# A change to a kernel

A Trainium2 kernel in Tile for eight cores. Each change is traced through the code before it is run; then its result is given, and at the end why.

## The inputs

From the reference program:

~~~python
kernel_name = 'mk_adj_resnorm_d2_adj_r2_974245'
_drawn_inputs = setup_float32
def setup_float32(seed: int=0):
    np.random.seed(seed)
    _w = jnp.asarray
    def _rec_inputs():
        import jax
        import jax.numpy as jnp
        _gk = jax.random.key(0)
        x = -0.0005207 + 1.001 * jax.random.normal(jax.random.fold_in(_gk, 1), (8192, 128), jnp.float32)
        _a = jax.random.bernoulli(jax.random.fold_in(_gk, 2), 0.000244141, (8192, 8192))
        _a = jnp.logical_or(_a, jnp.eye(8192, dtype=bool))
        _af = _a.astype(jnp.float32)
        _af = _af * jax.random.uniform(jax.random.fold_in(_gk, 3), (8192, 8192), jnp.float32, 0.05, 1)
        adj = _af
        return (x, adj)
    x, adj = _rec_inputs()
    def _L0_gnn_setup():
        import jax, jax.numpy as jnp
        import numpy as np
        ALPHA = 0.1
        N, F = (8192, 128)
        key = jax.random.key(0)
        k1, k2, k3 = jax.random.split(key, 3)
        x = jax.random.normal(k1, (N, F), dtype=jnp.float32)
        adj = jax.random.uniform(k2, (N, N), dtype=jnp.float32)
        h = jax.random.normal(k3, (N, F), dtype=jnp.float32)
        return {'x': x, 'adj': adj, 'h': h}
    _L0_gnn_all = _L0_gnn_setup()
    _L0_gnn_in = {k: v for k, v in _L0_gnn_all.items() if k in ('h',)}
    del _L0_gnn_all
    def _L1_gnn_setup():
        import jax, jax.numpy as jnp
        import numpy as np
        N = 6144
        F_IN = 128
        F_OUT = 128
        key = jax.random.key(0)
        k1, k2, k3, k4, k5, k6, k7 = jax.random.split(key, 7)
        stdv = 1.0 / np.sqrt(F_OUT)
        return {'feats': jax.random.normal(k1, (N, F_IN), dtype=jnp.float32), 'node_adj': jax.random.normal(k2, (N, N), dtype=jnp.float32), 'edge_adj': jax.random.normal(k3, (N, N), dtype=jnp.float32), 'node_weight': jax.random.uniform(k4, (2 * F_IN, F_OUT), dtype=jnp.float32, minval=-stdv, maxval=stdv), 'node_bias': jax.random.uniform(k5, (F_OUT,), dtype=jnp.float32, minval=-stdv, maxval=stdv), 'edge_weight': jax.random.uniform(k6, (F_IN, F_OUT), dtype=jnp.float32, minval=-stdv, maxval=stdv), 'edge_bias': jax.random.uniform(k7, (F_OUT,), dtype=jnp.float32, minval=-stdv, maxval=stdv)}
    _L1_gnn_all = _L1_gnn_setup()
    _L1_gnn_in = {k: v for k, v in _L1_gnn_all.items() if k in ('node_weight', 'node_bias', 'edge_weight', 'edge_bias')}
    del _L1_gnn_all
    return {'x': x, 'adj': adj, 'L0_gnn_h': _L0_gnn_in['h'], 'L1_gnn_node_weight': _L1_gnn_in['node_weight'], 'L1_gnn_node_bias': _L1_gnn_in['node_bias'], 'L1_gnn_edge_weight': _L1_gnn_in['edge_weight'], 'L1_gnn_edge_bias': _L1_gnn_in['edge_bias']}
def setup_float32(seed=0):
    import zlib
    import numpy as np
    out = dict(_drawn_inputs(seed))
    spreads = {}
    factors = {}
    for name, (base, spread) in spreads.items():
        noise = np.random.default_rng([zlib.crc32(name.encode()), seed]).standard_normal(out[name].shape)
        drawn = base * np.exp(spread * noise) if base else spread * noise
        out[name] = jnp.asarray(drawn.astype(out[name].dtype))
    for name, factor in factors.items():
        out[name] = (out[name] * factor).astype(out[name].dtype)
    return out
def setup_inputs():
    return {k: jnp.asarray(v).astype(jnp.bfloat16) for k, v in setup_float32(0).items()}
~~~

## The kernel

This version passes the check below.

~~~python
import contextlib
import numpy as np
import concourse.bass as bass
from concourse import mybir
from concourse.masks import make_identity
BF = mybir.dt.bfloat16
F32 = mybir.dt.float32
U32 = mybir.dt.uint32
ALU = mybir.AluOpType
ACT = mybir.ActivationFunctionType
ET = mybir.EngineType
GROUP = [list(range(8))]
LP = 32
LW = 2 * LP
IU = [(0, 0, 128), (1, 0, 128), (2, 0, 128), (3, 0, 128 - LP), (3, 128 - LP, 128)]
JU = [[0], [1], [2], [3], [4, 5], [6, 7]]
def input_shard_spec():
    s = ("core_a", "core_b", "hbm")
    return {"adj": (s, None), "L0_gnn_h": (s, None)}
def kernel(tc, ins, outs):
    nc = tc.nc
    x, adj, h = ins["x"], ins["adj"], ins["L0_gnn_h"]
    wn, bn = ins["L1_gnn_node_weight"], ins["L1_gnn_node_bias"]
    we, be = ins["L1_gnn_edge_weight"], ins["L1_gnn_edge_bias"]
    out = outs[0]
    V, S, T, G = nc.vector, nc.scalar, nc.tensor, nc.gpsimd
    pid = nc.sync.partition_id()
    adj_v = adj.rearrange("(g r k) (q m) -> k g q r m", g=4, r=32, k=8, q=4, m=2048)
    x_v = x.rearrange("(p c k) f -> p c (k f)", c=8, p=128, k=8)
    out_v = out.rearrange("(c p k) f -> p c k f", c=8, p=128, k=8)
    with contextlib.ExitStack() as es:
        const = es.enter_context(tc.sbuf_pool(name="const", bufs=1))
        xgp = es.enter_context(tc.sbuf_pool(name="xg", bufs=1))
        work = es.enter_context(tc.sbuf_pool(name="work", bufs=1))
        zps = es.enter_context(tc.psum_pool(name="zp", bufs=2))
        accs = es.enter_context(tc.psum_pool(name="acc", bufs=1))
        sgA = es.enter_context(tc.sbuf_pool(name="sgA", bufs=4))
        raw_stack = contextlib.ExitStack()
        rawp = raw_stack.enter_context(tc.sbuf_pool(name="raw", bufs=1))
        adjT = [const.tile([128, 8, 4, 256, 2], BF, name=f"adjT{u}") for u in range(4)]
        adjT32 = [t[:].rearrange("p c b i e -> p (c b i e)").bitcast(U32).rearrange(
            "p (cb g r) -> p cb g r", cb=32, g=8) for t in adjT]
        xs = xgp.tile([128, 8, 1024], BF, name="xs", offset=0)
        x1l = const.tile([128, 8, 128], BF, name="x1l")
        x1g = [const.tile([128, 8, len(ks), 128], BF, name=f"x1g{u}") for u, ks in enumerate(JU)]
        lh = const.tile([128, 2, 8, 128], BF, name="lh")
        res = const.tile([128, 8, 128], BF, name="res")
        wp_t = const.tile([128, 128], BF, name="wp")
        wn_t = const.tile([128, 128], BF, name="wn")
        we_t = const.tile([128, 128], BF, name="we")
        bias = const.tile([128, 2, 128], BF, name="bias")
        warm = idc = wec = const.tile([128, 128], BF, name="warm")
        sel = const.tile([128, 2, LW], BF, name="sel")
        eps1 = const.tile([128, 1], F32, name="eps1")
        eps2 = const.tile([128, 1], F32, name="eps2")
        id32 = const.tile([128, 128], F32, name="id32")
        idb = const.tile([128, 128], BF, name="idb")
        V.memset(warm[:], 0.0)
        S.preload_act_table_set("natural_log_exp_and_others")
        raws = {}
        SLOT = {(k, g): v for k in range(8) for g, v in enumerate({0: (0, 1, 2, 3), 1: (0, 1, 2, 0), 2: (3, 1, 2, 0)}.get(k, (1, 2, 0, 3)))}
        def load(k, g):
            raw = rawp.tile([128, 2048], BF, name="raw", tag=f"raw{SLOT[k, g]}")
            nc.sync.dma_start(out=raw[:], in_=adj_v[k, g])
            raws[k, g] = raw
        def load_lh(a, b):
            nc.sync.dma_start(out=lh[:, 0, a:b], in_=x[bass.ds(pid * 1024, 1024), :].rearrange("(p k) f -> p k f", k=8)[:, a:b])
            nc.sync.dma_start(out=lh[:, 1, a:b], in_=h.rearrange("(p k) f -> p k f", k=8)[:, a:b])
        def load_x(c):
            nc.sync.dma_start(out=xs[:, c], in_=x_v[:, c])
        G.memset(sel[:], 0.0)
        G.memset(eps1[:], 1e-5 / 0.81)
        G.memset(eps2[:], 1e-5)
        make_identity(nc, id32[:])
        G.tensor_copy(out=idb[:], in_=id32[:])
        for k in range(2):
            G.tensor_copy(out=sel[:, k, k * LP:(k + 1) * LP], in_=id32[:, 128 - LP:128])
        G.tensor_scalar(out=id32[:], in0=id32[:], scalar1=1.0 / 128, scalar2=None, op0=ALU.subtract)
        def residual(E, a):
            t = work.tile([128, 2, 128], F32, name="rt", tag="u")
            E.tensor_scalar(out=t[:], in0=lh[:, 1, a:a + 2], scalar1=0.1 / 0.9, scalar2=None, op0=ALU.mult)
            E.scalar_tensor_tensor(out=res[:, a:a + 2], in0=lh[:, 0, a:a + 2], scalar=1 / 0.9, in1=t[:], op0=ALU.mult, op1=ALU.add)
        def transposes(k, gs=range(4), parts=(32,)):
            u, ki = k // 2, k % 2
            for g in gs:
                r32 = raws[k, g][:].bitcast(U32).rearrange("p (r cb) -> p cb r", r=32, cb=32)
                o = 0
                for n in parts:
                    V.transpose(out=adjT32[u][:, o:o + n, ki * 4 + g], in_=r32[:, o:o + n])
                    o += n
        zt = {}
        def ph1(k):
            u, ki = k // 2, k % 2
            zt[k] = zps.tile([128, 128], F32, name="z")
            for t in range(64):
                c, kk = t // 8, t % 8
                T.matmul(zt[k][:], lhsT=adjT[u][:, c, kk // 2, ki * 128:(ki + 1) * 128, kk % 2],
                         rhs=xs[:, c, kk * 128:(kk + 1) * 128], start=(t == 0), stop=(t == 63 and k > 2))
            if k < 3:
                T.matmul(zt[k][:], lhsT=idb[:], rhs=res[:, k], start=False, stop=True)
        def add_residual(k):
            zs = work.tile([128, 128], F32, name="zs", tag="x2")
            sm = small("sm")
            V.scalar_tensor_tensor(out=zs[:], in0=zt[k][:], scalar=1.0, in1=res[:, k], op0=ALU.mult, op1=ALU.add, accum_out=sm[:])
            zt[k] = zs
            zt[k, "sm"] = sm
        def ph1_part(k, r0, r1):
            u, ki = k // 2, k % 2
            if r0 == 0:
                zt[k, "T"] = zps.tile([128, 128], F32, name="z")
            for t in range(64):
                c, kk = t // 8, t % 8
                T.matmul(zt[k, "T"][:, r0:r1], lhsT=xs[:, c, kk * 128:(kk + 1) * 128],
                         rhs=adjT[u][:, c, kk // 2, ki * 128 + r0:ki * 128 + r1, kk % 2],
                         start=(r0 == 0 and t == 0), stop=False, skip_group_check=True)
            if r1 == 128:
                T.matmul(zt[k, "T"][:], lhsT=res[:, k], rhs=idb[:], start=False, stop=True, skip_group_check=True)
        def ph1_evac(k):
            if k == 1:
                zT = work.tile([128, 1, 128], F32, name="zT", tag="x2")
            else:
                zT = work.tile([128, 2, 128], BF, name="zT", tag="x2")
            S.copy(out=zT[:, 0], in_=zt[k, "T"][:])
            if k == 2:
                V.tensor_tensor(out=zT[:, 1], in0=zt[k, "T"][:], in1=zT[:, 0], op=ALU.subtract)
            zt[k] = zT
        def ph1_turn(k):
            zT = zt[k]
            zt[k] = zps.tile([128, 128], F32, name="z")
            for n in range(k):
                T.matmul(zt[k][:], lhsT=zT[:, n], rhs=(id32 if k == 1 else idc)[:], start=(n == 0), stop=(n == k - 1))
        def small(tag):
            return work.tile([128, 1], F32, name=tag, bufs=2)
        def ln1(k):
            z = zt[k]
            junk = work.tile([128, 128], BF, name="junk")
            nm, sq, lg, rs, nr = (small(t) for t in ("nm", "sq", "lg", "rs", "nr"))
            if (k, "sm") in zt:
                sm = zt[k, "sm"]
            else:
                sm = small("sm")
                S.activation(out=junk[:], in_=z[:], func=ACT.Identity, accum_out=sm[:])
            S.mul(nm[:], sm[:], -1.0 / 128)
            S.activation(out=junk[:], in_=z[:], func=ACT.Square, bias=nm[:], accum_out=sq[:])
            S.activation(out=lg[:], in_=sq[:], func=ACT.Ln, scale=1.0 / 128, bias=eps1[:])
            S.activation(out=rs[:], in_=lg[:], func=ACT.Exp, scale=-0.5)
            S.activation(out=nr[:], in_=nm[:], func=ACT.Copy, scale=rs[:])
            S.activation(out=x1l[:, k], in_=z[:], func=ACT.Identity, scale=rs[:], bias=nr[:])
        def ln1_centred(k):
            z = zt[k]
            junk = work.tile([128, 128], BF, name="junk")
            sq, lg, rs = (small(t) for t in ("sq", "lg", "rs"))
            S.activation(out=junk[:], in_=z[:], func=ACT.Square, accum_out=sq[:])
            S.activation(out=lg[:], in_=sq[:], func=ACT.Ln, scale=1.0 / 128, bias=eps1[:])
            S.activation(out=rs[:], in_=lg[:], func=ACT.Exp, scale=-0.5)
            S.activation(out=x1l[:, k], in_=z[:], func=ACT.Copy, scale=rs[:])
        def exchange(u):
            ks = JU[u]
            with tc.collective(replica_groups=GROUP, shared_outs=[x1g[u][:]], sems=1) as cc:
                (recv,) = cc.sems
                inc = cc.remote_dma_broadcast_einops(x1g[u][:], x1l[:, ks[0]:ks[0] + len(ks)], remote_sem=recv,
                                                     repeat="R (a b) k f -> S (R a) b k f", sizes={"a": 16, "b": 8})
                cc.wait_inc(recv, inc, acquire=[x1g[u][:]])
        def width(i):
            return 2 * (IU[i][2] - IU[i][1])
        acc = {}
        for i in range(4):
            w = width(i)
            a = accs.tile([128, 512], F32, name=f"ps{i}")
            acc[i, "p"], acc[i, "s"] = (a, 0), (a, w)
        a = accs.tile([128, 512], F32, name="e01")
        acc[0, "e"], acc[1, "e"] = (a, 0), (a, 256)
        a = accs.tile([128, 512], F32, name="e2")
        acc[2, "e"] = (a, 0)
        again = {(3, "e"): (acc[0, "e"][0], 0), (4, "p"): (acc[0, "p"][0], 0), (4, "s"): (acc[0, "p"][0], LW),
                 (4, "e"): (acc[2, "p"][0], 0)}
        acc.update(again)
        ed4 = acc[1, "p"][0]
        adjv = [t[:].rearrange("p c b (k i) e -> p c b k i e", k=2) for t in adjT]
        opened = set()
        def warmup(n):
            for _ in range(4 * n):
                T.matmul(acc[3, "p"][0][:, 0:128], lhsT=warm[:], rhs=warm[:], start=True, stop=True)
        def mm(i, nm, off, w, rhs, last):
            a, o = acc[i, nm]
            bank = (id(a), (i, nm) in again)
            st = bank not in opened
            opened.add(bank)
            out_ = a[:, o + off:o + off + rhs.free_size()]
            if len(rhs.shape) == 3:
                out_ = out_.rearrange("p (k i) -> p k i", k=2)
            T.matmul(out_, lhsT=w, rhs=rhs, start=st, stop=last, skip_group_check=True)
        sg = {}
        def span(rows):
            if len(rows) == 3:
                return (rows[0] % 2) * 128 + rows[1], rows[2] - rows[1]
            return (rows[0] % 2) * 128, 128 * len(rows)
        def signs(pool, i, js, c0, cs, ks):
            u, r0, r1 = IU[i]
            e0, n = js[0] % 2, len(js)
            w = span(ks)[1] if ks else width(i)
            pt = pool.tile([128, cs, w, n], BF, name="pt")
            st = pool.tile([128, cs, w, n], BF, name="st")
            sg[i, js, c0, ks] = (pt, st)
            if r1 - r0 == 128:
                o = span(ks)[0] if ks else 0
                blk = adjT[u][:, c0:c0 + cs, js[0] // 2, o:o + w, e0:e0 + n]
                pv, sv = pt[:], st[:]
            else:
                blk = adjv[u][:, c0:c0 + cs, js[0] // 2, :, r0:r1].rearrange("p c k i e -> p c k (i e)")
                pv, sv = (t[:].rearrange("p c (k i) e -> p c k (i e)", k=2) for t in (pt, st))
            V.tensor_scalar(out=pv, in0=blk, scalar1=0.0, scalar2=None, op0=ALU.is_gt)
            V.tensor_scalar(out=sv, in0=blk, scalar1=0.0, scalar2=None, op0=ALU.is_lt)
        done_e = set()
        UJ = {k: (u, k - ks[0]) for u, ks in enumerate(JU) for k in ks}
        def x1w(c, kj):
            u, e = UJ[kj]
            return x1g[u][:, c, e]
        def edge(i, c, kj, ks=None):
            u, r0, r1 = IU[i]
            if ks is None:
                off, rhs = 0, adjv[u][:, c, kj // 2, :, r0:r1, kj % 2]
            else:
                off, w = span(ks)
                rhs = adjT[u][:, c, kj // 2, off:off + w, kj % 2]
            mm(i, "e", off, x1w(c, kj), rhs, kj == 7 and c == 7)
        def edge_blocks(blocks):
            blocks = list(blocks)
            while blocks:
                ki, kj = blocks.pop(0)
                ks = [ki]
                if (ki ^ 1, kj) in blocks:
                    blocks.remove((ki ^ 1, kj))
                    ks = sorted([ki, ki ^ 1])
                for c in range(8):
                    edge(ki // 2, c, kj, ks)
                done_e.update((k, kj) for k in ks)
        def products(i, js, c0, cs, which, rows, only=None, tiles=range(8)):
            for c in range(c0, c0 + cs):
                if c not in tiles:
                    continue
                for e, kj in enumerate(js):
                    if only is not None and kj != only:
                        continue
                    if "e" in which:
                        ks = [k for k in (2 * i, 2 * i + 1) if (k, kj) not in done_e] if i < 3 else None
                        if ks != []:
                            edge(i, c, kj, ks)
                    if "p" in which:
                        pt, st = sg[i, js, c0, rows]
                        o = span(rows)[0] if rows else 0
                        mm(i, "p", o, x1w(c, kj), pt[:, c - c0, :, e], c == 7 and kj == 7)
                        mm(i, "s", o, x1w(c, kj), st[:, c - c0, :, e], c == 7 and kj == 7)
        fin = {}
        def evac_ps(i):
            pb = work.tile([128, width(i)], BF, name=f"pb{i // 4}")
            nb = work.tile([128, width(i)], BF, name=f"nb{i // 4}")
            for t, nm in ((pb, "p"), (nb, "s")):
                a, o = acc[i, nm]
                S.copy(out=t[:], in_=a[:, o:o + width(i)])
            fin[i] = {"p": pb, "n": nb}
        def evac_e(i):
            eb = work.tile([128, width(i)], BF, name=f"eb{i // 4}")
            a, o = acc[i, "e"]
            S.copy(out=eb[:], in_=a[:, o:o + width(i)])
            fin[i]["e"] = eb
        def node_mm(i):
            u_, r0, r1 = IU[i]
            w = r1 - r0
            nd = zps.tile([w, 2, 128], F32, name="z")
            for k in range(2):
                sl = slice(k * w, (k + 1) * w)
                T.matmul(nd[:, k], lhsT=fin[i]["p"][:, sl], rhs=wp_t[:], start=True, stop=False)
                T.matmul(nd[:, k], lhsT=fin[i]["n"][:, sl], rhs=wn_t[:], start=False, stop=True)
            r = work.tile([w, 2, 128], F32, name="r")
            V.tensor_tensor(out=r[:], in0=nd[:], in1=bias[0:w, 0:1].broadcast_to([w, 2, 128]), op=ALU.add)
            V.scalar_tensor_tensor(out=r[:], in0=r[:], scalar=0.0, in1=res[r0:r1, 2 * u_:2 * u_ + 2], op0=ALU.max, op1=ALU.add)
            fin[i]["r"] = r
        def edge_mm(i):
            w = width(i) // 2
            ed = zps.tile([w, 2, 128], F32, name="z")
            for k in range(2):
                T.matmul(ed[:, k], lhsT=fin[i]["e"][:, k * w:(k + 1) * w], rhs=we_t[:], start=True, stop=True)
            fin[i]["ed"] = ed
        def rstd(mv, w, n):
            lg = work.tile([w, n], F32, name="lg2")
            rs = work.tile([w, n], F32, name="rs2")
            S.activation(out=lg[:], in_=mv[:, :, 1], func=ACT.Ln, bias=eps2[0:w])
            S.activation(out=rs[:], in_=lg[:], func=ACT.Exp, scale=-0.5)
            return rs
        def ln2_a(i):
            u_, r0, r1 = IU[i]
            w = r1 - r0
            u = work.tile([w, 2, 128], F32, name="u", tag="u")
            V.tensor_tensor(out=u[:], in0=fin[i]["r"][:], in1=fin[i]["ed"][:], op=ALU.add)
            bst = work.tile([w, 2, 6], F32, name="bst")
            mv = work.tile([w, 2, 2], F32, name="bmv")
            for k in range(2):
                V.bn_stats(out=bst[:, k], in_=u[:, k])
            for k in range(2):
                V.bn_aggr(out=mv[:, k], in_=bst[:, k])
            fin[i]["ln"] = (u, mv, rstd(mv, w, 2))
        def ln2_b(i):
            u, mv, rs = fin[i]["ln"]
            u_, r0, r1 = IU[i]
            x2 = work.tile([r1 - r0, 2, 128], BF, name="x2", tag="x2")
            for k in range(2):
                V.tensor_scalar(out=x2[:, k], in0=u[:, k], scalar1=mv[:, k, 0:1], scalar2=rs[:, k:k + 1],
                                op0=ALU.subtract, op1=ALU.mult)
            gather(i, x2[:], "R p k f -> S p R k f")
        def gather(i, x2, pattern, **kw):
            u_, r0, r1 = IU[i]
            g = gat[r0:r1, :, 2 * u_:2 * u_ + 2]
            with tc.collective(replica_groups=GROUP, shared_outs=[g], sems=1) as cc:
                (recv,) = cc.sems
                inc = cc.remote_dma_broadcast_einops(g, x2, remote_sem=recv, repeat=pattern, **kw)
                cc.wait_inc(recv, inc, acquire=[g])
            nc.sync.dma_start(out=out_v[r0:r1, :, 2 * u_:2 * u_ + 2], in_=g)
        def centre_we():
            bst = work.tile([128, 6], F32, name="bst", tag="bst")
            mv = work.tile([128, 2], F32, name="bmv", tag="bmv")
            V.bn_stats(out=bst[:], in_=we_t[:])
            V.bn_aggr(out=mv[:], in_=bst[:])
            V.tensor_scalar(out=wec[:], in0=we_t[:], scalar1=mv[:, 0:1], scalar2=None, op0=ALU.subtract)
        def last_node():
            ed = ed4[0:LW, 0:128]
            for k in range(2):
                T.matmul(ed, lhsT=sel[:, k], rhs=res[:, 6 + k], start=(k == 0), stop=(k == 1), skip_group_check=True)
            nd = zps.tile([LW, 128], F32, name="z")
            T.matmul(nd[:], lhsT=fin[4]["p"][:], rhs=wp_t[:], start=True, stop=False)
            T.matmul(nd[:], lhsT=fin[4]["n"][:], rhs=wn_t[:], start=False, stop=True)
            r = work.tile([LW, 128], F32, name="r", tag="r")
            r2 = work.tile([LW, 128], F32, name="r2", tag="u")
            rb = work.tile([LW, 128], BF, name="rb", tag="eb0")
            sm = work.tile([LW, 1], F32, name="sm4")
            V.tensor_tensor(out=r[:], in0=nd[:], in1=bias[0:LW, 0], op=ALU.add)
            V.scalar_tensor_tensor(out=r2[:], in0=r[:], scalar=0.0, in1=ed, op0=ALU.max, op1=ALU.add, accum_out=sm[:])
            V.tensor_scalar(out=sm[:], in0=sm[:], scalar1=1.0 / 128, scalar2=None, op0=ALU.mult)
            V.tensor_scalar(out=rb[:], in0=r2[:], scalar1=sm[:], scalar2=None, op0=ALU.subtract)
            fin[4]["r"] = rb
        def last():
            evac_e(4)
            ed = ed4[0:LW, 0:128]
            T.matmul(ed, lhsT=idb[0:LW, 0:LW], rhs=fin[4]["r"][:], start=True, stop=False, skip_group_check=True)
            T.matmul(ed, lhsT=fin[4]["e"][:], rhs=wec[:], start=False, stop=True, skip_group_check=True)
            junk = work.tile([LW, 128], BF, name="junk4", tag="pb0")
            sq, lg, rs = (work.tile([LW, 1], F32, name=t) for t in ("sq4", "lg4", "rs4"))
            S.activation(out=junk[:], in_=ed, func=ACT.Square, accum_out=sq[:])
            S.activation(out=lg[:], in_=sq[:], func=ACT.Ln, scale=1.0 / 128, bias=eps2[0:LW])
            S.activation(out=rs[:], in_=lg[:], func=ACT.Exp, scale=-0.5)
            x2 = work.tile([LW, 128], BF, name="x24", tag="junk")
            S.activation(out=x2[:], in_=ed, func=ACT.Copy, scale=rs[:])
            gather(4, x2[:], "R (k p) f -> S p R k f", sizes={"k": 2, "p": LP})
        fill = {0: [(0, 0)], 1: [(1, 0)], 2: [(0, 1), (1, 1), (2, 0), (2, 1)],
                3: [(3, 0), (3, 1), (0, 2), (1, 2), (2, 2), (3, 2)],
                4: [(4, 0), (4, 1), (0, 3), (1, 3), (2, 3), (3, 3)],
                5: [(5, 0), (5, 1), (4, 2), (5, 2), (4, 3), (5, 3)],
                6: [(0, 4), (1, 4), (0, 5), (1, 5), (2, 4), (3, 4)], 7: [(2, 5), (3, 5)]}
        E0, E1 = (0, (0,), 0, 8, (0,)), (0, (1,), 0, 8, (0,))
        E2, E3 = ([(k // 2, (0, 1), 0, 8, (k, r0, r0 + 64)) for r0 in (0, 64)] for k in (1, 2))
        E4 = [(1, (0, 1), c0, 4, (3,)) for c0 in (0, 4)]
        def edge_half(ki, kj, r0):
            for c in range(8):
                edge(ki // 2, c, kj, (ki, r0, r0 + 64))
            done_e.add((ki, kj))
        def early_signs(*es):
            for i, js, c0, cs, rows in es:
                signs(sgA, i, js, c0, cs, rows)
        def early(*es, only=None, tiles=range(8)):
            for i, js, c0, cs, rows in es:
                products(i, js, c0, cs, "ps", rows, only, tiles)
        steps = []
        steps += [(i, (0, 1), c0, 8, "e", None) for i in (0, 1) for c0 in (0,)]
        for i, w in ((0, "pse"), (1, "pse"), (2, "pse"), (3, "pse"), (4, "ps"), (4, "e")):
            for js in ((0, 1), (2, 3), (4, 5), (6, 7))[i < 2:]:
                cs = 8 if i == 4 else 2
                steps += [(i, js, c0, cs, w, None) for c0 in range(0, 8, cs)]
        need = [s for s in steps if "p" in s[4]]
        st = dict(done=0, signed=0, cur=0)
        pos_of = {s[:3] + s[5:]: n_ for n_, s in enumerate(need)}
        todo = []
        def sign_to(n, pools):
            while st["signed"] < min(n, len(need)):
                signs(pools[st["signed"] % len(pools)], *need[st["signed"]][:4], need[st["signed"]][5])
                st["signed"] += 1
        def run_step(ahead):
            s = steps[st["done"]]
            i, js, c0, cs, w, rows = s
            if "p" in w:
                st["cur"] = pos_of[s[:3] + s[5:]] + 1
            sign_to(st["cur"] + ahead, (sgA, sgB))
            for t in [t for t in todo if t[0] <= st["done"]]:
                todo.remove(t)
                t[1]()
            products(*s)
            st["done"] += 1
            d = st["done"]
            if js[-1] == 7 and c0 + cs == 8:
                if w == "pse":
                    tasks = (0, evac_ps), (0, evac_e), (2, node_mm), (3, edge_mm), (5, ln2_a), (6, ln2_b)
                    if i == 3:
                        tasks = (0, evac_ps), (0, evac_e), (1, node_mm), (2, edge_mm), (3, ln2_a), (3, ln2_b)
                elif w == "ps":
                    tasks = (0, evac_ps), (1, lambda i: last_node())
                else:
                    tasks = ()
                for dt, f in tasks:
                    todo.append((d + dt, lambda f=f, i=i: f(i)))
        with tc.manual_schedule(engines={ET.PE, ET.DVE, ET.Activation, ET.Pool, ET.SP}):
            load_x(0)
            for g in range(4):
                load(0, g)
            for c in range(1, 8):
                if c == 6:
                    load_lh(0, 2)
                load_x(c)
            for k in range(1, 8):
                for g in range(4):
                    load(k, g)
                    if (k, g) == (2, 3):
                        load_lh(2, 4)
                    if (k, g) == (3, 3):
                        load_lh(4, 8)
                if k == 5:
                    nc.sync.dma_start(out=wp_t[:], in_=wn[0:128, :])
                    nc.sync.dma_start(out=wn_t[:], in_=wn[128:256, :])
                    nc.sync.dma_start(out=we_t[:], in_=we[:, :])
                    for n_, v in enumerate((bn, be)):
                        nc.sync.dma_start(out=bias[:, n_], in_=v.rearrange("(o f) -> o f", o=1).broadcast_to([128, 128]))
            warmup(24)
            def after(k):
                (ln1_centred if (k, "T") in zt else ln1)(k)
                for u, ks in enumerate(JU):
                    if ks[-1] == k:
                        exchange(u)
            transposes(0)
            early_signs(E0)
            residual(V, 0)
            ph1(0)
            after(0)
            warmup(5)
            G.tensor_copy(out=idc[:], in_=id32[:])
            transposes(1, (0, 1), (8, 8, 8, 8))
            transposes(1, (2,))
            early_signs(E2[0])
            transposes(1, (3,), (12, 20))
            early_signs(E2[1])
            ph1_part(1, 0, 32)
            ph1_part(1, 32, 64)
            edge_blocks([(0, 0)])
            early(E0)
            edge_half(1, 0, 0)
            early(E2[0], only=0)
            ph1_part(1, 64, 128)
            ph1_evac(1)
            edge_half(1, 0, 64)
            early(E2[1], only=0)
            ph1_turn(1)
            after(1)
            transposes(2, (0,))
            transposes(2, (1,), (8, 8, 16))
            early_signs(E3[0])
            transposes(2, (2,))
            transposes(2, (3,), (4, 4, 8, 16))
            residual(V, 2)
            ph1_part(2, 0, 64)
            edge_half(2, 0, 0)
            early(E3[0], only=0)
            ph1_part(2, 64, 128)
            early_signs(E1)
            ph1_evac(2)
            edge_half(2, 0, 64)
            edge_half(2, 1, 0)
            edge_half(2, 1, 64)
            edge_half(1, 1, 0)
            ph1_turn(2)
            after(2)
            edge_half(1, 1, 64)
            edge_blocks([(0, 1)])
            early(*E2, only=1)
            early(E1)
            transposes(3, (0, 1))
            early_signs(E3[1])
            transposes(3, (2,))
            transposes(3, (3,), (12, 20))
            early(E3[0], only=1)
            early(E3[1])
            for k in range(3, 8):
                if k in (4, 6):
                    residual(V, k)
                ph1(k)
                if k < 7:
                    transposes(k + 1, (0,))
                    if k == 3:
                        early_signs(E4[0])
                    transposes(k + 1, (1,))
                else:
                    centre_we()
                    sign_to(2, (sgA,))
                add_residual(k)
                if k < 7:
                    if k == 3:
                        early_signs(E4[1])
                    transposes(k + 1, (2,))
                    transposes(k + 1, (3,), (12, 20))
                after(k)
                edge_blocks(fill.get(k, ()))
                if k == 3:
                    early(*E4)
            for k in range(8):
                G.tensor_tensor(out=res[:, k], in0=x1l[:, k], in1=bias[:, 1], op=ALU.add)
            gat = xgp.tile([128, 8, 8, 128], BF, name="gat", offset=0)
            raw_stack.close()
            sgB = es.enter_context(tc.sbuf_pool(name="sgB", bufs=4, reuse_waits="tile"))
            while st["done"] < len(steps):
                run_step(5)
            for t in todo:
                t[1]()
            last()
~~~

## The check

Each version is built for the chip and then run in the instruction-level simulator with its race detector on. The run must end, and the outputs must be finite and agree with the reference within bounds. A version can fail by a data race, a semaphore race, a deadlock, NaN or inf, wrong values, a read of memory that it has not written, or a refusal by the build. The simulator fills memory that was never written with NaN and refuses most reads of bytes that still belong to an earlier tile. Tile gives a tile its slot at its first write; tiles of one tag take their slots in the order in which the code first writes them, while other ready work may be reordered; a deadlock over slots is found when the kernel is built.

## Change 1, to the kernel above

~~~diff
--- before.py
+++ after.py
@@ -344,12 +344,11 @@
             T.matmul(ed, lhsT=idb[0:LW, 0:LW], rhs=fin[4]["r"][:], start=True, stop=False, skip_group_check=True)
             T.matmul(ed, lhsT=fin[4]["e"][:], rhs=wec[:], start=False, stop=True, skip_group_check=True)
             junk = work.tile([LW, 128], BF, name="junk4", tag="pb0")
-            sq, lg, rs = (work.tile([LW, 1], F32, name=t) for t in ("sq4", "lg4", "rs4"))
+            sq, rs = (work.tile([LW, 1], F32, name=t) for t in ("sq4", "rs4"))
             S.activation(out=junk[:], in_=ed, func=ACT.Square, accum_out=sq[:])
-            S.activation(out=lg[:], in_=sq[:], func=ACT.Ln, scale=1.0 / 128, bias=eps2[0:LW])
-            S.activation(out=rs[:], in_=lg[:], func=ACT.Exp, scale=-0.5)
+            G.tensor_scalar(out=rs[:], in0=sq[:], scalar1=128 * 1e-5, scalar2=-0.5, op0=ALU.add, op1=ALU.pow)
             x2 = work.tile([LW, 128], BF, name="x24", tag="junk")
-            S.activation(out=x2[:], in_=ed, func=ACT.Copy, scale=rs[:])
+            V.tensor_scalar(out=x2[:], in0=ed, scalar1=rs[:], scalar2=128 ** 0.5, op0=ALU.mult, op1=ALU.mult)
             gather(4, x2[:], "R (k p) f -> S p R k f", sizes={"k": 2, "p": LP})
         fill = {0: [(0, 0)], 1: [(1, 0)], 2: [(0, 1), (1, 1), (2, 0), (2, 1)],
                 3: [(3, 0), (3, 1), (0, 2), (1, 2), (2, 2), (3, 2)],
~~~

### Trace

1. The diff has one hunk, inside `last()`.
 - The tuple `sq, lg, rs` becomes `sq, rs`: tag `lg4`, a [32 or 64, 1] F32 tile, disappears. `LW` is 64, so the shapes are [64, 1].
 - Two ScalarE activations (Ln, then Exp) become one `G.tensor_scalar` on `sq` and `rs`, with add then pow.
 - The final ScalarE Copy from PSUM `ed` becomes `V.tensor_scalar` from `ed` to `x2`, with scalars `rs[:]` and `128 ** 0.5`.

2. Arithmetic. The old code gives rs = exp(-0.5·ln(sq/128 + 1e-5)) = (sq/128 + 1e-5)^-0.5. The new code gives rs = (sq + 128e-5)^-0.5 = (128·(sq/128 + 1e-5))^-0.5 = 128^-0.5·(old rs). The product then carries `128 ** 0.5` = 11.31, so x2 = ed·old rs. The formulas are equal.

3. Does `eps2` matter? It holds 1e-5 by `G.memset(eps2[:], 1e-5)`, which equals the new constant after scaling by 128. It is still read by `rstd`. No orphaned name remains: `lg` was used only in the removed lines of `last()`.

4. GpSimd operands. `sq` and `rs` come from `work`, an SBUF pool, so the rule that GpSimd cannot touch PSUM is met. Both scalars are immediates. Is two-op `tensor_scalar` on G accepted? The kernel already issues `G.tensor_scalar(... scalar2=None, op0=ALU.subtract)`, with one op only. `ALU.pow` as op1 appears nowhere else in the code; the Trainium skill does not say which engines take pow. The base is sq + 0.00128, strictly positive because sq sums squares, so pow with -0.5 yields no NaN or inf. Nothing printed refuses it; this stays a residual doubt about the build.

5. VectorE operands. `in0=ed` is `ed4[0:64, 0:128]`, F32 PSUM, 64 partitions. `rs[:]` is an SBUF pointer scalar [64, 1] F32. `scalar2` is an immediate. The PSUM page of the Trainium skill allows one tensor input from PSUM and does not count pointer scalars. The output is SBUF BF [64, 128], so the 4-byte PSUM write rule is not touched. A mix of pointer and immediate in one `tensor_scalar` is new here (`ln2_b` uses two pointers), but the skill's VectorE page describes scalar operands each as an immediate or a [P, 1] operand, so the mix fits that description.

6. Does the new V read of `ed` race with another engine in that bank? Bank `acc[1, "p"][0]` is written by the two PE matmuls in `last()`, the second with `stop=True`, then read by the Square activation, then by V. V needs `rs`, which needs G, which needs `sq`, which comes from the Square's accumulator. That data chain puts V after Square's completion, and Square after the matmul. Tile tracks each edge by tile and emits the semaphores, so no two engines share the bank at once.

7. Cross-engine order under `manual_schedule`. The engines run their queues in program order. Queue tails: PE finishes matmuls; Activation runs `evac_e(4)` and Square; Pool then runs pow; DVE then runs the multiply; the collective follows. Pool's earlier work is the `res` adds over k and the memsets, plus whatever it issues for the broadcasts; none depends on `last()`. No cycle: PE → ACT → Pool → DVE → gather.

8. Slots. `x2` uses tag "junk", bufs=1 in `work`, as before. Earlier holders are the `junk` tiles of `ln1` and `ln1_centred`, written by ScalarE and all finished by step k=7. Previously ScalarE wrote x24 after its own writes; now DVE does, so a release wait must cross engines. Tile's release depends on all accessors, and the DVE write comes after Square in the data chain, itself later on ScalarE than those. `junk4` takes tag `pb0`, unchanged; its predecessor `pb` of unit 3 was read by `node_mm(3)`, executed earlier from `todo`. `sq4` and `rs4` each get one first write and no reuse.

9. Space. One [64, 1] F32 tag is removed and none added, so SBUF use shrinks.

10. First writes before reads. `sq` is written by `accum_out=sq[:]`; `rs` by G over all 64 partitions; `x2` in full by V before `gather(4, x2[:], ...)`, whose [64, 128] shape splits into k=2, p=32 as before. Pool reads `sq` written by ScalarE, so the Q7-core staleness between consecutive Pool instructions does not arise.

11. Precision: x2 is BF, as before, with F32 inside VectorE; the ScalarE table error of Ln and Exp is replaced by pow. The values stay within bounds.

12. Weighing. The riskiest new access is DVE reading PSUM `ed` just after ScalarE; it closes on `in0=sq[:]` feeding `rs`, which orders it. The remaining doubt is acceptance of `ALU.pow` on GpSimd. The forecast is a pass.

Verdict before the run: it passes the check (chance of passing: 87 in 100).

### Result

The version was refused by the build.

~~~text
AssertionError: tensor_scalar on nc.gpsimd: op0=add and op1=pow must each be one of bypass, add, subtract, mult, max, min, is_equal, is_gt, is_ge, is_le, is_lt, the Pool engine's TENSOR_SCALAR op set (neuron-cc: NCC_IXCG966 "Instruction engine check failed (Pool)"; a bit-vector op pair is a Vector-engine-only form there, NCC_IBIR766). not_equal and the bit-vector ops run on nc.vector.tensor_scalar; divide, pow, mod and abs_max on neither engine's tensor_scalar
~~~

## Trying a fix

The message refuses the one `G.tensor_scalar` with `op0=add` and `op1=pow`: on `nc.gpsimd` each op must come from the printed Pool set. `add` is in it and `pow` is not, and neither engine's `tensor_scalar` takes `pow`, so moving the line to VectorE would be refused too. The line that the change put in place of Ln and Exp set it off; step 4 left this point as a doubt. No other printed line uses `ALU.pow`. A repair has to form (sq + 128e-5)^-0.5 another way. Pool can keep the legal add, in place on `sq`; ScalarE then gives exp(-0.5·ln(sq)), written through `rs` without the `lg4` tile. This value still lacks the factor 128^0.5, so the new VectorE product, with `128 ** 0.5`, stays as it is.

~~~diff
--- before.py
+++ after.py
@@ -347,5 +347,7 @@
             sq, rs = (work.tile([LW, 1], F32, name=t) for t in ("sq4", "rs4"))
             S.activation(out=junk[:], in_=ed, func=ACT.Square, accum_out=sq[:])
-            G.tensor_scalar(out=rs[:], in0=sq[:], scalar1=128 * 1e-5, scalar2=-0.5, op0=ALU.add, op1=ALU.pow)
+            G.tensor_scalar(out=sq[:], in0=sq[:], scalar1=128 * 1e-5, scalar2=None, op0=ALU.add)
+            S.activation(out=rs[:], in_=sq[:], func=ACT.Ln)
+            S.activation(out=rs[:], in_=rs[:], func=ACT.Exp, scale=-0.5)
             x2 = work.tile([LW, 128], BF, name="x24", tag="junk")
             V.tensor_scalar(out=x2[:], in0=ed, scalar1=rs[:], scalar2=128 ** 0.5, op0=ALU.mult, op1=ALU.mult)
~~~

The Pool line now has one legal op with `scalar2=None`, the form already used on `id32`. Ln and Exp are in the preloaded table set. The in-place writes of `sq` and `rs` form a chain from Square to Pool to ScalarE to VectorE, with no cycle. The remaining risk is a refusal that the first one hid, in the VectorE line with a pointer and an immediate; its operands look legal, so a pass is likely. Chance of passing: 92 in 100.

The patched version passed the check.

The run confirms that the build accepts the one-op Pool `add` with Ln and Exp, and the product with a pointer and an immediate; it was not run on a chip. The patch cures the fault by removing `pow`. It gives up part of the change: two of the three ScalarE activations are back, with a Pool step between Square and Ln. The VectorE product and the loss of `lg4` remain. The printed code shows no other line to mend.

## Why change 1 failed

The rule that decides the case is the builder's: each op of a Pool `tensor_scalar` must belong to a fixed set, and one op outside it stops the build before anything is simulated. The rule comes from the message. Before the change, `last()` formed the power on ScalarE with `func=ACT.Ln` and `func=ACT.Exp`, so `last()` asked Pool for no ALU op.

On a chip. The build refuses this version, so no program exists and nothing reaches a chip.

The trace in hindsight. Step 4 reached the right place and asked whether the two-op form on G is accepted. It noted that `ALU.pow` as op1 "appears nowhere else in the code", closed with "Nothing printed refuses it", and step 12 carried the doubt into a pass at 87. Legality was taken from silence. The printed code gave a warning: every rstd there, in `ln1`, `ln1_centred`, `rstd` and the old `last()`, goes through Ln and Exp on ScalarE, and the only Pool `tensor_scalar` uses `ALU.subtract`. That does not prove a refusal; the deciding op set is a builder rule that the code does not print.

Step 11's "The values stay within bounds" was never tested for this version. The pass of the patched version bears on the algebra of step 2, since it keeps the 128e-5 and the `128 ** 0.5`, but says nothing of the accuracy of `pow`, which it no longer uses. Step 7's list of Pool's earlier work leaves out `make_identity`, the copies into `idb`, `sel` and `idc`, and the subtract on `id32`. None of these depends on `last()`, so its conclusion stands.

To carry over. When a change puts a `tensor_scalar` on Pool, check each of its ops against that engine's op set. By the message, `pow` is refused in `tensor_scalar` on both Pool and VectorE; for a positive base, Ln and Exp on ScalarE form the same power, up to their table error.
